# A change to a kernel

A Trainium2 kernel in raw Bass. Each change is traced through the code before it is run; then its result is given, and at the end why.

## The inputs

From the reference program:

~~~python
kernel_name = 'mk_hybrid_d1_jaxref_r8_30f164'
~~~

The reference program's inputs, by name, type and shape:

~~~text
L0_attn_a_x: float32 [8, 256, 128]
L0_attn_a_Qw: float32 [128, 128]
L0_attn_a_Kw: float32 [128, 128]
L0_attn_a_Vw: float32 [128, 128]
L0_attn_b_W_DQ: float32 [64, 8]
L0_attn_b_W_UQ: float32 [8, 64]
L0_attn_b_W_DKV: float32 [128, 8]
L0_attn_b_W_UKV: float32 [16, 128]
L0_attn_b_W_QR: float32 [64, 8]
L0_attn_b_W_KR: float32 [64, 8]
L0_attn_b_W_O: float32 [8, 8]
L0_attn_b_q_norm_w: float32 [8]
L0_attn_b_k_norm_w: float32 [8]
L0_ffn_ln1_g: float32 [128]
L0_ffn_ln1_b: float32 [128]
L0_ffn_ln2_g: float32 [128]
L0_ffn_ln2_b: float32 [128]
L0_ffn_wq: float32 [128, 128]
L0_ffn_bq: float32 [128]
L0_ffn_wk: float32 [128, 128]
L0_ffn_bk: float32 [128]
L0_ffn_wv: float32 [128, 128]
L0_ffn_bv: float32 [128]
L0_ffn_wo: float32 [128, 128]
L0_ffn_bo: float32 [128]
L0_ffn_gate_w: float32 [128, 8]
L0_ffn_gate_b: float32 [8]
L0_ffn_w1: float32 [8, 128, 512]
L0_ffn_b1: float32 [8, 512]
L0_ffn_w2: float32 [8, 512, 128]
L0_ffn_b2: float32 [8, 128]
~~~

## The kernel

This version passes the check below. Parts that the changes do not touch are left out, as marked.

~~~python
from contextlib import ExitStack
import concourse.bass as bass
from concourse import mybir
F32 = mybir.dt.float32
BF16 = mybir.dt.bfloat16
I32 = mybir.dt.int32
ALU = mybir.AluOpType
ACT = mybir.ActivationFunctionType
AX_X = mybir.AxisListType.X
P = 128
B, S = 8, 256
T = B * S
NT = T // P
CH = 512
NC = T // CH
H, DH = 16, 8
E, F = 8, 512
# ... lines 18 to 28 stand in the diff
NEG = -1e30
ONES16 = 0x3F803F80
HEAD_SCALE = DH ** -0.5
PB = P * S
QPARTS = 5
GC = 8 * DH + 8
def at_least(eng, sem, count):
    if isinstance(count, int) and count <= 0:
        return
    eng.wait_ge(sem, count)
def hybrid_block_kernel(nc, a, out):
    ctx = ExitStack()
    with ctx:
        ctx.enter_context(nc.allow_non_contiguous_dma("small weights are laid out on load"))
        def sb(name, shape, dt=F32):
            return ctx.enter_context(nc.sbuf_tensor(name, shape, dt))
        def sems(prefix, names):
            each = {n: ctx.enter_context(nc.semaphore(prefix + "_" + n)) for n in names.split()}
            return each
        q_parts = nc.dram_tensor("q_parts", (B, QPARTS, P * S), BF16, kind="Internal")
        k_parts = nc.dram_tensor("k_parts", (B, 3, P * S), BF16, kind="Internal")
        hat_rows = [nc.dram_tensor(f"hat_rows{i}", (T, 2 * P), F32, kind="Internal") for i in range(2)]
        moe_out = nc.dram_tensor("moe_out", (T, P), F32, kind="Internal")
        X = sb("X", [P, T])
        HAT = sb("HAT", [P, T])
        UV = sb("UV", [P, 2 * T])
        U, V = UV[:, 0:T], UV[:, T:2 * T]
        XT = sb("XT", [P, T])
        QP = sb("QP", [P, 3 * T], BF16)
        KP = sb("KP", [P, 3 * T], BF16)
        QS = sb("QS", [P, SLOTS * SLOT], BF16)
        KS = sb("KS", [P, SLOTS * SLOT], BF16)
        VP = sb("VP", [P, 2 * H * 32])
        PR = sb("PR", [P, 8 * CH])
        OT = sb("OT", [P, S])
        OTOK = sb("OTOK", [P, S])
        RC = sb("RC", [P, S])
        RES, RES2 = (sb(n, [P, 2 * CH]) for n in ("RES", "RES2"))
        MN = sb("MN", [P, 2 * 2 * 8])
        MHL = sb("MHL", [P, 2 * 2 * 16], BF16)
        MT = sb("MT", [16, 2 * S], BF16)
        W1 = sb("W1", [P, E * F])
        W2 = sb("W2", [P, E * F])
        B1C = sb("B1C", [P, E * FC])
        B2R = sb("B2R", [P, E * P])
        wa = {n: sb("a_" + n, [P, P]) for n in ("Qw", "Kw", "Vw")}
        WN = RES[:, 0:2 * P]
        WQ, WK, WV, WO = (sb(n, [P, P]) for n in ("WQ", "WK", "WV", "WO"))
        GW = sb("GW", [P, E])
        GBR = sb("GBR", [P, E])
        BVR = sb("BVR", [P, P])
        BOR = sb("BOR", [P, P])
        COLS = sb("COLS", [P, 8])
        BQ, BK, G1, BE1, G2, BE2, QNW, KNW = (COLS[:, i:i + 1] for i in range(8))
        EPS = sb("EPS", [P, 3])
        TABLE = sb("TABLE", [P, 2])
        BDQK = sb("BDQK", [P, 2 * P])
        BDQ, BDK = BDQK[:, 0:P], BDQK[:, P:2 * P]
        BDG, BDV, BDO = (sb(n, [P, P]) for n in ("BDG", "BDV", "BDO"))
        SMALL = sb("SMALL", [P, 64])
        IDF = sb("IDF", [P, P])
        IDB = sb("IDB", [P, P], BF16)
        MSK = sb("MSK", [P, 2 * P], BF16)
        TRI = sb("TRI", [P, P], BF16)
        ONB = sb("ONB", [P, P], BF16)
        SELT = sb("SELT", [P, GC])
        BLK = sb("BLK", [P, P])
        BLKP = sb("BLKP", [P, P])
        BLKO = sb("BLKO", [P, P])
        REV = sb("REV", [P, E1])
        UPTO = sb("UPTO", [P, E * E])
        J128 = sb("J128", [P, NT])
        I24 = sb("I24", [P, NR])
        IOTA = sb("IOTA", [P, P])
        COL = sb("COL", [P, 1])
        ST = sb("ST", [P, NT * 6])
        tok = {n: sb("t_" + n, [P, NT]) for n in ("a", "b", "mean", "var", "std", "rstd", "c", "rt", "nm", "rs")}
        R = {n: RES[:, i * P:(i + 1) * P] for i, n in enumerate(("lg", "eq", "hw", "slot"))}
        HOTB = sb("HOTB", [P, NT * E], BF16)
        G9 = sb("G9", [P, NT * E1], BF16)
# ... lines 109 to 113 left out
        CMP = RC[:, 0:NR * (E - 1)]
        CMPU = RES[:, 4 * P:4 * P + NR * (E - 1)]
        EXF, TAF = (sb(n, [P, NR]) for n in ("EXF", "TAF"))
        EXI = sb("EXI", [P, NR], I32)
        TAU = sb("TAU", [P, NR], I32)
# ... lines 119 to 122 left out
        OWN = sb("OWN", [P, NR])
# ... lines 124 to 132 left out
        XST, YS, W1S, MIDT = ([PR[:, o + i * w:o + (i + 1) * w] for i in range(n)]
                              for o, w, n in ((0, P, 2), (2 * P, P, NY), ((NY + 2) * P, F, 2), ((NY + 10) * P, F, 2)))
        XROW = [UV[:, 2 * i * P:(2 * i + 2) * P] for i in range(NT)]
        XS, YROW = ([x[:, h * P:(h + 1) * P] for x in XROW] for h in range(2))
# ... lines 137 to 139 left out
        PAIR1 = KP[:, NT * 2 * NT:NT * 2 * NT + NT * NR]
        B1R = RES2[0:E * FC, 0:P]
        HITF = KP[:, NT * 2 * NT + NT * NR:NT * 3 * NT + NT * NR].rearrange("p (t i) -> p t i", i=NT)
# ... lines 143 to 152 left out
        ffn_names = ("v_var v_std v_hat v_xt_ps v_xt logits hot below prefix experts taus "
                     "tile1 slot1 sums gids pair1 pair_sums x_t x_tb x_k w1 up mid relu down out y xu back0 back1 back2 back3")
# ... lines 155 to 172 left out
        def phase_end(eng, own, k):
            eng.drain().then_inc(own, 1)
            for other in (ph["pe"], ph["act"], ph["dve"], ph["pool"], ph["sp"]):
                if other is not own:
# ... lines 177 to 259 left out
        def transpose_act(act, s, gain=None, bias=None, chunks=range(NC)):
            for c in chunks:
                act.wait_ge(s["xt_ps"], c + 1)
                dst = XT[:, c * CH:(c + 1) * CH]
                if gain is None:
# ... lines 265 to 414 left out
        def next_pe(pe, s, core, b, n):
            if n == 4:
                c = next_chunk(b, 5)
                if c is not None:
# ... lines 419 to 423 left out
                if c is not None:
# ... lines 425 to 429 left out
            if n == 12:
                c = next_chunk(b, 4)
                if c is not None:
# ... lines 433 to 438 left out
                if c is not None:
# ... lines 440 to 442 left out
        def next_out(pe, s, b, u):
            if u == 0:
                c = next_chunk(b, 5)
                if c is not None:
                    pe.wait_ge(s["r2"], 2 * c + 1)
                c = next_chunk(b, 6)
                if c is not None:
                    pe.wait_ge(s["v_ev"], c + 1)
            else:
                c = next_chunk(b, 4)
                if c is not None:
                    pe.wait_ge(s["xt"], c + 1)
                c = next_chunk(b, 5)
                if c is not None:
# ... lines 457 to 459 left out
        def next_act(act, s, b, n):
# ... lines 461 to 467 left out
            if n == 6:
                c = next_chunk(b, 4)
                if c is not None:
# ... lines 471 to 479 left out
                if c is not None:
# ... lines 481 to 487 left out
                if c is not None:
                    act.wait_ge(s["v_ps"], c + 1)
                    act.activation(V[:, c * CH:(c + 1) * CH], bank[5][:, :], ACT.Copy).then_inc(s["v_ev"], 1)
            if n == 10:
                c = next_chunk(b, 5)
                if c is not None:
                    second(c, 0)
            if n == 14:
                c = next_chunk(b, 4)
                if c is not None:
# ... lines 498 to 501 left out
                if c is not None:
                    first_part(c, 1)
            if n == 2:
                c = next_chunk(b, 6)
                if c is not None:
                    second(c, 1)
        def next_dve(dve, s, core, b, n):
# ... lines 509 to 520 left out
            if c is not None:
# ... lines 522 to 560 left out
            if c is not None:
# ... lines 562 to 565 left out
        def next_pool(pool, s, b, r):
# ... lines 567 to 573 left out
            if c is not None and r == 2:
                third(c, 0)
            c = next_chunk(b, 6)
            if c is not None:
# ... lines 578 to 583 left out
            if c is not None:
# ... lines 585 to 593 left out
        def core_pe(pe, s, merged):
# ... lines 595 to 599 left out
            def scores(b, n):
# ... lines 601 to 610 left out
                for qt in range(2):
                    last = pe.matmul(dst[:, qt * S:(qt + 1) * S], QS[0:SHIFT, bass.ds(slot_of(b) + n * S + qt * P, P)],
                                     KS[0:SHIFT, bass.ds(slot_of(b) + n * S, S)], start=True, stop=True)
                last.then_inc(s["scored"], 1)
            def causal_scores(b, g, j):
# ... lines 616 to 620 left out
                for i in range(n):
                    o = slot_of(b) + (first + i) * S
                    pe.matmul(bank[m % 2][:, i * w:(i + 1) * w], QS[0:SHIFT, bass.ds(o + qt * P, P)],
                              KS[0:SHIFT, bass.ds(o, w)], start=i == 0, stop=False)
# ... lines 625 to 627 left out
            def shifted(b, n):
# ... lines 629 to 634 left out
                for kt in range(2):
                    lo = P if causal(b) and kt else 0
                    d = dst[:, kt * S:kt * S + S - lo]
                    last = pe.matmul(d, KS[:, bass.ds(slot_of(b) + n * S + kt * P, P)],
                                     QS[:, bass.ds(slot_of(b) + n * S + lo, S - lo)],
# ... lines 640 to 924 left out
        def core_sp(sp, s, parts, merged):
            batches = 2 * B if merged else B
            def store_next(c):
# ... lines 928 to 931 left out
                sp.dma_start(bass.AP(k_parts, 6 * c * PB, [[S, P], [PB, 6], [1, S]]),
                             KP[:, 6 * c * S:6 * (c + 1) * S].rearrange("p (x s) -> p x s", s=S)).then_inc(stored, 16)
                for b in (2 * c, 2 * c + 1):
                    for first, n in ((0, 3), (3, 2)):
                        sp.dma_start(bass.AP(q_parts, (QPARTS * b + first) * PB, [[S, P], [PB, n], [1, S]]),
                                     QP[:, 3 * b * S:(3 * b + n) * S].rearrange("p (i s) -> p i s", s=S))\
                            .then_inc(stored, 16)
            def store_parts(c):
                sp.wait_ge(s_pre["q_done"], 2 * (c + 1))
                sp.dma_start(bass.AP(k_parts, 6 * c * PB, [[S, P], [PB, 6], [1, S]]),
                             KP[:, 6 * c * S:6 * (c + 1) * S].rearrange("p (x s) -> p x s", s=S)).then_inc(parts[c], 16)
                for b in (2 * c, 2 * c + 1):
                    for first, n in ((0, 3), (3, 2)):
                        sp.dma_start(bass.AP(q_parts, (QPARTS * b + first) * PB, [[S, P], [PB, n], [1, S]]),
                                     QP[:, 3 * b * S:(3 * b + n) * S].rearrange("p (i s) -> p i s", s=S))\
                            .then_inc(parts[c], 16)
            def store_batch(b, stored):
                sp.dma_start(bass.AP(k_parts, 3 * b * PB, [[S, P], [PB, 3], [1, S]]),
                             KP[:, 3 * b * S:3 * (b + 1) * S].rearrange("p (x s) -> p x s", s=S)).then_inc(stored, 16)
                for first, n in ((0, 3), (3, 2)):
                    sp.dma_start(bass.AP(q_parts, (QPARTS * b + first) * PB, [[S, P], [PB, n], [1, S]]),
# ... lines 953 to 966 left out
            def rows_in(b, lo, hi, sem):
                o = slot_of(b)
                for i in range(3):
                    rows = slice(3 * DH * i, 3 * DH * (i + 1))
                    sp.dma_start(QS[rows, o + lo:o + hi],
                                 bass.AP(q_parts, (QPARTS * (b % B) + i) * PB + lo, [[SLOT, 3 * DH], [1, hi - lo]])).then_inc(sem, 16)
                    sp.dma_start(KS[rows, o + lo:o + hi],
                                 bass.AP(k_parts, 3 * (b % B) * PB + lo, [[SLOT, 3 * DH], [1, hi - lo]])).then_inc(sem, 16)
# ... lines 975 to 985 left out
            for b in range(SLOTS, batches):
                load(b)
                if merged:
                    c = next_chunk(b, B - 1)
                    if c is not None:
# ... lines 991 to 1080 left out
        def expert_reg(eng, i):
            return eng.value_load(EXI[0:1, i:i + 1], min_val=0, max_val=E - 1)
        def ffn_post_pe(pe, s, turn, first_layer):
# ... lines 1084 to 1112 left out
            def pair_sums():
                pe.wait_ge(s["pair1"], 1)
                for t in range(NT):
                    last = pe.matmul(bank[5][:, 0:NR], SLOT1[:, t * P:(t + 1) * P],
                                     PAIR1[:, t * NR:(t + 1) * NR], start=(t == 0), stop=(t == NT - 1))
# ... lines 1118 to 1122 left out
            for k in range(NR + 2):
                i = k
                if i < NT:
                    pe.wait_ge(rows[f"in{i}"], 16 * (turn + 1))
                    at_least(pe, s["x_tb"], i - 1)
                    pe.transpose(bank[i % 2][:, 0:P], XS[i], IDF[:, :]).then_inc(s["x_t"], 1)
                i = k - 1
                if 0 <= i < NR:
# ... lines 1131 to 1140 left out
                if 0 <= i < NR:
# ... lines 1142 to 1144 left out
                    for c in range(FC):
                        last = pe.matmul(bank[6 + i % 2][:, 0:P], MIDT[i % 2][:, c * P:(c + 1) * P],
                                         W2[:, bass.ds(e * F + c * P, P)], start=(c == 0), stop=(c == FC - 1))
                    last.then_inc(s["down"], 1)
            pe.wait_ge(s["out"], NR)
            if first_layer:
                pe.wait_ge(s["back0"], 16)
        def ffn_post_act(act, s):
# ... lines 1153 to 1156 left out
            for k in range(NR + 1):
                i = k
                if i < NT:
                    act.wait_ge(s["x_t"], i + 1)
                    act.activation(tile_(XALL, i), bank[i % 2][:, 0:P], ACT.Identity, scale=G2, bias=BE2)\
                        .then_inc(s["x_tb"], 1)
                if i < NR:
                    tau = act.value_load(TAU[0:1, i:i + 1], min_val=0, max_val=NT - 1)
                    act.wait_ge(s["x_tb"], min(i, NT - 1) + 1)
                    at_least(act, s["up"], i - 1)
                    act.activation(XST[i % 2], XALL[:, bass.ds(tau * P, P)], ACT.Copy).then_inc(s["x_k"], 1)
# ... lines 1168 to 1171 left out
        def ffn_post_dve(dve, s, turn, first_layer):
# ... lines 1173 to 1179 left out
            def over_t(row):
                return row.rearrange("p (o e) -> p o e", o=1).to_broadcast([P, NT, E])
# ... lines 1182 to 1184 left out
            hot = te(HOTB[:, :])
            dve_then(dve, dve.tensor_tensor(lg, te(bank[4][:, 0:P]), over_t(GBR[:, :]), ALU.add))
            dve_then(dve, dve.tensor_reduce(out=TOP[:, :], in_=lg, axis=AX_X, op=ALU.max))
            dve_then(dve, dve.tensor_tensor(eq, lg, over_e(TOP[:, :]), ALU.is_equal))
            dve_then(dve, dve.tensor_tensor(eq, eq, over_t(REV[:, 0:E]), ALU.mult))
            dve_then(dve, dve.tensor_reduce(out=TOP[:, :], in_=eq, axis=AX_X, op=ALU.max))
            dve.tensor_tensor(hot, over_e(TOP[:, :]), over_t(REV[:, 0:E]), ALU.is_equal).then_inc(s["hot"], 1)
            dve_then(dve, dve.tensor_tensor(G9[:, :].rearrange("p (t e) -> p t e", e=E1),
                                            TOP[:, :].rearrange("p (t o) -> p t o", o=1).to_broadcast([P, NT, E1]),
                                            REV[:, :].rearrange("p (o e) -> p o e", o=1).to_broadcast([P, NT, E1]),
                                            ALU.is_gt))
            with nc.allow_low_precision(reason="counts of at most 16 tiles"):
                below = dve.tensor_reduce(out=CNT9[:, :], in_=G9[:, :].rearrange("p (t e) -> p e t", e=E1), axis=AX_X,
                                          op=ALU.add)
            below.then_inc(s["below"], 1)
            dve.wait_ge(s["prefix"], 1)
            dve_then(dve, dve.tensor_tensor(sl, te(bank[5][:, 0:P]), hot, ALU.mult))
            dve.tensor_copy(SLSE[:, NT:], bank[5][:, P:P + E1])
            dve_then(dve, dve.tensor_reduce(out=SLSE[:, 0:NT], in_=sl, axis=AX_X, op=ALU.add))
            dve_then(dve, dve.tensor_copy(SLOTI[:, :], SLSE[:, :]))
            dve_then(dve, dve.tensor_scalar(HII[:, :], SLOTI[:, :], 7, None, ALU.arith_shift_right))
            dve_then(dve, dve.tensor_copy(HIF[:, :], HII[:, :]))
            dve_then(dve, dve.scalar_tensor_tensor(out=LOF[:, :], in0=HIF[:, :], scalar=-float(P), in1=SLSE[:, :],
                                                   op0=ALU.mult, op1=ALU.add))
            first, within = HIF[:, NT:NT + E], LOF[:, NT:NT + E]
            hit = TILE1.rearrange("p (t k i) -> p t k i", k=2, i=NT)
            dve.tensor_scalar(RT_["u"][:, :], within, 0.0, None, ALU.is_gt)
            dve_then(dve, dve.tensor_tensor(HITF, HIF[:, 0:NT].rearrange("p (t o) -> p t o", o=1).to_broadcast([P, NT, NT]),
                                            I24[:, 0:NT].rearrange("p (o i) -> p o i", o=1).to_broadcast([P, NT, NT]),
                                            ALU.is_equal))
            dve.tensor_scalar(hit[:, :, 0, :], HITF, COL[:, :], None, ALU.mult)
            dve.tensor_tensor(hit[:, :, 1, :], HITF,
                              J128[:, :].rearrange("p (t o) -> p t o", o=1).to_broadcast([P, NT, NT]),
                              ALU.mult).then_inc(s["tile1"], 1)
            for c in range(NC):
                dve.tensor_tensor(SLOT1[:, c * CH:(c + 1) * CH].rearrange("p (t s) -> p t s", s=P),
                                  LOF[:, 4 * c:4 * c + 4].rearrange("p (t o) -> p t o", o=1).to_broadcast([P, 4, P]),
                                  IOTA[:, :].rearrange("p (o s) -> p o s", o=1).to_broadcast([P, 4, P]),
                                  ALU.is_equal).then_inc(s["slot1"], 1)
            upto = lambda x: x.rearrange("p (e j) -> p e j", j=E)
            dve_then(dve, dve.tensor_tensor(upto(RC[:, 0:E * E]), upto(UPTO[:, :]),
                                            RT_["u"][:, :].rearrange("p (o j) -> p o j", o=1).to_broadcast([P, E, E]),
                                            ALU.mult))
            dve_then(dve, dve.tensor_reduce(out=RT_["w"][:, :], in_=upto(RC[:, 0:E * E]), axis=AX_X, op=ALU.add))
            dve.wait_ge(s["sums"], 1)
            dve.tensor_copy(GIDS[:, :], bank[4][:, 0:NT]).then_inc(s["gids"], 1)
            def by_pair(x):
                return x.rearrange("p (k j) -> p k j", j=E - 1)
            def over_k(row):
                return row.rearrange("p (o j) -> p o j", o=1).to_broadcast([P, NR, E - 1])
            dve_then(dve, dve.tensor_tensor(RT_["c"][:, :], first, RT_["w"][:, :], ALU.add))
            dve_then(dve, dve.tensor_tensor(by_pair(CMP), over_k(RT_["c"][:, 1:E]),
                                            I24[:, :].rearrange("p (k o) -> p k o", o=1).to_broadcast([P, NR, E - 1]),
                                            ALU.is_le))
            dve.tensor_tensor(by_pair(CMPU), by_pair(CMP), over_k(RT_["u"][:, 1:E]), ALU.mult)
            dve_then(dve, dve.tensor_reduce(out=EXF[:, :], in_=by_pair(CMP), axis=AX_X, op=ALU.add))
            dve.tensor_copy(EXI[:, :], EXF[:, :]).then_inc(s["experts"], 1)
            dve_then(dve, dve.tensor_reduce(out=TAF[:, :], in_=by_pair(CMPU), axis=AX_X, op=ALU.add))
            dve_then(dve, dve.tensor_tensor(TAF[:, :], I24[:, :], TAF[:, :], ALU.subtract))
            dve.tensor_scalar(TAU[:, :], TAF[:, :], float(NT - 1), None, ALU.min).then_inc(s["taus"], 1)
            dve.wait_ge(s["experts"], 1)
            if first_layer:
                dve.wait_ge(ld["moe"], 48)
            expert = [expert_reg(dve, i) for i in range(2)]
            def first_weights(i):
                at_least(dve, s["up"], i - 1)
                dve.tensor_copy(W1S[i % 2], W1[:, bass.ds(expert[i] * F, F)]).then_inc(s["w1"], 1)
            first_weights(0)
            first_weights(1)
            dve_then(dve, dve.tensor_tensor(hw, hot, over_t(RT_["w"][:, :]), ALU.mult))
            dve_then(dve, dve.tensor_reduce(out=KAP[:, :], in_=hw, axis=AX_X, op=ALU.add))
            dve_then(dve, dve.tensor_tensor(KAP[:, :], KAP[:, :], HIF[:, 0:NT], ALU.add))
            dve.tensor_tensor(PAIR1.rearrange("p (t i) -> p t i", i=NR),
                              KAP[:, :].rearrange("p (t o) -> p t o", o=1).to_broadcast([P, NT, NR]),
                              I24[:, :].rearrange("p (o i) -> p o i", o=1).to_broadcast([P, NT, NR]),
                              ALU.is_equal).then_inc(s["pair1"], 1)
            def own_rows():
                dve.wait_ge(s["pair_sums"], 1)
                dve_then(dve, dve.tensor_copy(OWN[:, :], bank[5][:, 0:NR]))
            def evict(i):
# ... lines 1265 to 1275 stand in the diff
                i = k - 1
                if i < NR:
                    dve.wait_ge(s["up"], i + 1)
                    at_least(dve, s["down"], i - 1)
                    bias = B1C[:, bass.ds(expert[i] * FC, FC)].rearrange("p (c o) -> p c o", o=1)
                    dve.tensor_tensor(MIDT[i % 2].rearrange("p (c t) -> p c t", t=P),
                                      bank[2 + i % 2][:, :].rearrange("p (c t) -> p c t", t=P),
                                      bias.to_broadcast([P, FC, P]), ALU.add).then_inc(s["mid"], 1)
                i = k + 1
                if i < NR:
                    expert.append(expert_reg(dve, i))
# ... lines 1287 to 1301 stand in the diff
                pool.wait_ge(s["y"], i + E)
                pool.indirect_dma_start(bass.AP(dst, 0, [[P, T], [1, P]]),
                                        bass.IndirectOffsetOnAxis(GIDS[:, i:i + 1], 0), YROW[i], None)\
                    .then_inc(rows["out"], 16)
        def ffn_post_sp(sp, s, turn, hr, last_layer):
            def store(src, half, c):
                sp.dma_start(bass.AP(hr, 2 * c * CH * P + half * P, [[2 * P, P], [2 * P * P, CH // P], [1, P]]),
                             src[:, c * CH:(c + 1) * CH].rearrange("p (t c) -> p t c", c=P)).then_inc(rows["stored"], 16)
            sp.wait_ge(s["xu"], EARLY // 4)
            for c in range(EARLY // 4):
                store(X, 1, c)
            for c in range(NC):
                sp.wait_ge(s["v_hat"], 4 * c + 4)
                store(HAT, 0, c)
            sp.wait_ge(s["xu"], NC)
            store(X, 1, NC - 1)
            sp.wait_ge(rows["stored"], 32 * NC * (turn + 1))
            sp.wait_ge(rows["out"], 16 * NT * (turn + 1))
            if not last_layer:
                for c in range(NC):
                    sp.dma_start(X[:, c * CH:(c + 1) * CH].rearrange("p (t c) -> p t c", c=P),
                                 bass.AP(moe_out, c * CH * P, [[P, P], [P * P, CH // P], [1, P]])).then_inc(s[f"back{c}"], 16)
        def b_small_pe(pe):
            pe.wait_ge(prep["repeated"], 1)
            pe.matmul(bank[7][:, 0:P], TWS[0:64, 0:P], TWS[0:64, P:2 * P], start=True, stop=True)
            pe.matmul(bank[7][:, P:2 * P], TWS[:, 2 * P:3 * P], TWS[:, 3 * P:4 * P], start=True, stop=True)
            pe.matmul(bank[7][:, 2 * P:3 * P], TWS[0:64, 4 * P:5 * P], TWS[0:64, 5 * P:6 * P], start=True, stop=True)
            pe.matmul(bank[7][:, 3 * P:4 * P], TWS[:, 2 * P:3 * P], TWS[:, 6 * P:7 * P], start=True, stop=True)\
                .then_inc(prep["product"], 1)
        GROUPS = NT // 2
        QKB, VB, TB = (7, 0, 3), (1, 2), (4, 3, 2, 4)
        def b_pre_pe(pe, s):
            def x_turned(c):
                pe.wait_ge(s["hat"], 4 * c + 4)
                if c == NC - 1:
                    pe.wait_ge(s["r2"], 1)
                for i in range(4):
                    last = pe.transpose(bank[TB[c]][:, i * P:(i + 1) * P], hat_(4 * c + i), IDF[:, :])
                last.then_inc(s["xt_ps"], 1)
            def queries_keys(g):
                c = g // 2
                pe.wait_ge(s["xt"], c + 1)
                at_least(pe, s["scaled"], g - 2)
                for i in range(2):
                    last = pe.matmul(bank[QKB[g % 3]][:, i * S:(i + 1) * S], tile_(XT, 2 * g + i), BDQK[:, :],
                                     start=True, stop=True)
                last.then_inc(s["qk_ps"], 1)
            def products(g):
                queries_keys(g)
                half_values(g)
            def half_values(g):
                c = g // 2
                if g % 2 == 0:
                    at_least(pe, s["v_ev"], c - 1)
                if g == 2:
                    pe.wait_ge(s["xt"], 3)
                for i in range(2):
                    o = (2 * (g % 2) + i) * P
                    last = pe.matmul(bank[VB[c % 2]][:, o:o + P], tile_(XT, 2 * g + i), BDV[:, :],
                                     start=True, stop=True)
                if g % 2:
                    last.then_inc(s["v_ps"], 1)
            warm(pe, WARM)
            x_turned(0)
            products(0)
            products(1)
            x_turned(1)
            queries_keys(2)
            b_pre_turn(pe, s, 0)
            x_turned(2)
            b_pre_turn(pe, s, 1)
            half_values(2)
            products(3)
            products(4)
            x_turned(3)
            for g in range(5, GROUPS):
                products(g)
                b_pre_turn(pe, s, g - 3)
            b_pre_turn(pe, s, GROUPS - 3)
        def b_pre_turn(pe, s, g):
# ... lines 1382 to 1560 left out
        def _(sp):
            for sem, t, n in ((ld["x"], 0, 4), (ld["x_rest"], 4, NT - 4)):
                sp.dma_start(tile_(X, t, n).rearrange("p (t c) -> p t c", c=P),
                             bass.AP(a["x"].tensor, t * P * P, [[P, P], [P * P, n], [1, P]])).then_inc(sem, 16)
            for n in ("Qw", "Kw", "Vw"):
                sp.dma_start(wa[n][:, :], a[n]).then_inc(ld["wa"], 16)
            def column(dst, name, dims, first=0):
                sp.dma_start(dst, bass.AP(a[name].tensor, first, dims)).then_inc(ld["small"], 16)
            def repeated(dst, name, n, sem):
                sp.dma_start(dst, bass.AP(a[name].tensor, 0, [[0, P], [1, n]])).then_inc(sem, 16)
            for dst, name in ((WN[:, 0:P], "wq"), (WN[:, P:2 * P], "wk"), (WV[:, :], "wv")):
                sp.dma_start(dst, a[name]).then_inc(ld["ffn"], 16)
            sp.dma_start(B1R, bass.AP(a["b1"].tensor, 0, [[P, E * FC], [1, P]])).then_inc(ld["b1"], 16)
            for g in range(2):
                sp.dma_start(WO[64 * g:64 * g + 64, :],
                             bass.AP(a["wo"].tensor, 16 * g * P, [[32 * P, 4], [P, 16], [1, P]])).then_inc(ld["ffn"], 16)
# ... lines 1577 to 1595 left out
            sp.dma_start(W1[:, :].rearrange("p (e f) -> p e f", f=F),
                         bass.AP(a["w1"].tensor, 0, [[F, P], [P * F, E], [1, F]])).then_inc(ld["moe"], 16)
            sp.dma_start(W2[:, :].rearrange("p (g n) -> p g n", n=P),
                         bass.AP(a["w2"].tensor, 0, [[P, P], [P * P, E * FC], [1, P]])).then_inc(ld["moe"], 16)
# ... lines 1600 to 1617 left out
        def _(pool):
# ... lines 1619 to 1651 left out
            done(pool.iota(I24[:, :], [[1, NR]], base=0, channel_multiplier=0, allow_small_or_imprecise_dtypes=True))
# ... lines 1653 to 1765 left out
~~~

## The check

Each version is built for the chip and then run in the instruction-level simulator with its race detector on. The run must end, and the outputs must be finite and agree with the reference within bounds. A version can fail by a data race, a semaphore race, a deadlock, NaN or inf, wrong values, a read of memory that it has not written, or a refusal by the build. The simulator fills memory that was never written with NaN and refuses most reads of bytes that still belong to an earlier tile. The race detector takes semaphore waits and drains, with what follows from them, as order. Queue order serves between TensorE's matmuls and transposes, except in the row-tile case below; on another engine it does not order a compute instruction's write after an earlier compute instruction's read, whatever the distance. It also counts as data races, when nothing orders them, two engines on one PSUM bank and 32-partition quadrant, reads included; two matmuls from different row tiles of one tiling mode into one bank and quadrant; and two Pool instructions in which different Q7 cores both read or both write the same 16 partitions, the cores being counted from each operand's start partition. A wait on an engine's compute instruction covers its earlier compute instructions. Most reads of SBUF or PSUM bytes last written under another tensor's name are refused, padding included.

## Change 1, to the kernel above

~~~diff
--- before.py
+++ after.py
@@ -18,11 +18,12 @@
 FC = F // P
 NR = NT + E - 1
 SHIFT = P - 2
-NY = 2
+NY = 3
 E1 = E + 1
 WARM = 16
 DENSE = 12
 SLOTS = 3
+AHEAD = 4
 SLOT = H * S
 LN_EPS = 1e-5
 RMS_EPS = 1.1920929e-07
@@ -1265,11 +1266,12 @@
                 dve.wait_ge(s["down"], i + 1)
                 dve.tensor_tensor(YS[i % NY], bank[6 + i % 2][:, 0:P], B2R[:, bass.ds(expert[i] * P, P)], ALU.add)\
                     .then_inc(s["out"], 1)
-            def add_own(i):
-                tau = dve.value_load(TAU[0:1, i:i + 1], min_val=0, max_val=NT - 1)
+            def tile_reg(i):
+                return dve.value_load(TAU[0:1, i:i + 1], min_val=0, max_val=NT - 1)
+            def add_own(i, tau):
                 dve.wait_ge(s["out"], i + 1)
                 at_least(dve, s["y"], i)
-                row = UV[:, bass.ds(tau * (2 * P) + P, P)]
+                row = YROW[NT - 1] if tau is None else UV[:, bass.ds(tau * (2 * P) + P, P)]
                 dve.scalar_tensor_tensor(out=row, in0=YS[i % NY], scalar=OWN[:, i:i + 1], in1=row,
                                          op0=ALU.mult, op1=ALU.add).then_inc(s["y"], 1)
             for k in range(1, NR + 2):
@@ -1287,15 +1289,22 @@
                     first_weights(i)
                 if k == 2:
                     own_rows()
-                if k >= 3:
-                    add_own(k - 3)
+                if 3 <= k <= NR:
+                    tau = tile_reg(k - 3)
+                if k == NR:
+                    next_tau = tile_reg(k - 2)
                 if k >= 2:
                     evict(k - 2)
-            add_own(NR - 1)
+                if 3 <= k <= NR:
+                    add_own(k - 3, tau)
+                if k == NR:
+                    add_own(k - 2, next_tau)
+            add_own(NR - 1, None)
         def ffn_post_pool(pool, s, turn, hr, dst):
             pool.wait_ge(rows["stored"], 32 * NC * (turn + 1))
             pool.wait_ge(s["gids"], 1)
             for i in range(NT):
+                at_least(pool, s["x_t"], i - AHEAD + 1)
                 pool.indirect_dma_start(XROW[i], None, bass.AP(hr, 0, [[2 * P, T], [1, 2 * P]]),
                                         bass.IndirectOffsetOnAxis(GIDS[:, i:i + 1], 0)).then_inc(rows[f"in{i}"], 16)
             for i in range(NT):
~~~

### Trace

1. The hunks in order.
 - Constants: `NY` goes from 2 to 3 and `AHEAD = 4` appears. `NY` sizes `YS` and shifts `W1S` and `MIDT` inside `PR`, and it is the modulus in `evict` and `add_own`.
 - `add_own`: the register load of `TAU` moves out into `tile_reg`, and `tau is None` selects the static row `YROW[NT - 1]`.
 - The DVE loop: `evict(k - 2)` now precedes `add_own(k - 3)`. At `k == NR` two loads are made, and `add_own(k - 2)` runs as well. The last call is `add_own(NR - 1, None)`.
 - Pool: each gather first has `at_least(pool, s["x_t"], i - AHEAD + 1)`.

2. Does `PR` still hold the layout? `XST` is 0..2P and `YS` is 2P..5P. `W1S` starts at (NY+2)P = 5P and takes two of F = 4P, so it ends at 13P. `MIDT` starts at (NY+10)P = 13P and ends at 21P = 2688 columns. `PR` has 8*CH = 4096 columns, so no list overlaps another and none runs off the end. SBUF use does not grow. Some alias definitions are left out, so other names on 20P..21P cannot be excluded from print, and none is shown there.

3. Who writes the new bytes first? `YS[2]` is written whole by `evict(2)` before `add_own(2)` reads it behind `dve.wait_ge(s["out"], i + 1)`. `W1S` is written whole by `first_weights`, and `MIDT` by the `mid` add over FC*P = 512 columns. All are views of the same tensor `PR`, so no other tensor's name is involved.

4. Loop trips, with NT = 16, E = 8, NR = 23 and k running 1..24.
 - k=2: `own_rows`, `evict(0)`.
 - k=3: load tau 0, `evict(1)`, `add_own(0)`.
 - k=4: `evict(2)`, `add_own(1)`.
 - k=12: `evict(10)`, `add_own(9)`.
 - k=23: loads for 20 and 21, `evict(21)`, `add_own(20)`, `add_own(21)`.
 - k=24: `evict(22)`. After the loop: `add_own(22)`.
 Every index 0..22 is evicted once and added once, and each add follows its evict. No unset `tau` is used, because load and use share the condition `3 <= k <= NR`.

5. Can `evict(i)` overwrite a `YS` slot still being read? `evict` itself waits only for `down`, and DVE queue order does not order a write after an earlier read. Slot i%3 was last read by `add_own(i-3)`. Before `evict(i)` the queue holds `add_own(i-2)`, whose `at_least(dve, s["y"], i)` asks for y >= i-2. That count means adds 0..i-3 completed. For i=3, `add_own(1)` waits y >= 1, so add 0 is done. For i=10, `add_own(8)` waits y >= 8, so add 7 is done. For i=21, `add_own(19)` waits y >= 19, so add 18 is done. For i=22 the last preceding add is 21, which waits y >= 21, covering add 19. Three slots are exactly what the new order needs.

6. Is read-after-write within DVE covered? `add_own(i)` waits `out` >= i+1 for `YS` and y >= i for the residual row that the previous add may have written. `add_own(21)` right after `add_own(20)` at k=23 waits y >= 21. `OWN` is made at k=2 under `dve_then`, whose body is left out.

7. Are the `TAU` loads still after the write? At k=3 the load stands before any add, as the old load did: after `own_rows` of k=2. That function waits on `pair_sums`, fed by PE after `pair1`, a later DVE instruction than the `TAU` write. A wait on an engine's compute instruction covers its earlier compute instructions, so `TAU` is complete. The early load of index 21 reads the same finished table.

8. Is `YROW[NT - 1]` really the row for pair 22? `TAF` becomes k minus the sum over seven columns (E-1) of `CMPU`, each 0 or 1. At k=22 the sum is at most 7, so the difference is at least 15. `TAU` takes the minimum with NT-1 = 15, hence 15 for any routing. `YROW[15]` is `UV[:, 15*2P + P : 16*2P]`, identical to the dynamic slice with tau=15. It is a plain fp32 SBUF operand that `scalar_tensor_tensor` may use.

9. Could the static row collide with the gather of `XROW[15]`? PE waits `rows["in15"]` before transpose 15, and `down` 23 comes later on PE. `evict(22)` waits for it and `add_own(22)` waits `out`. The chain closes that. For earlier rows tau <= i, and PE waits for `in{i}` in trip i, before `down` of pair i.

10. Does the Pool throttle deadlock? For i = 0..3 the count is <= 0 and nothing is waited for. For i=4 it is x_t >= 1; for i=9, x_t >= 6; for i=15, x_t >= 12. Transpose j needs `in{j}` and x_tb >= j-1. Gather 15 needs transposes 0..11, whose gathers 0..11 were issued already; gather i always needs transpose i-4, four gathers behind. In between, PE trips need `up`/`down` work, which uses DVE weights and ACT copies. ACT copies pair i after `x_tb` of min(i,15)+1, tiles PE has already transposed. Printed DVE waits in the loop name `up`, `down`, `out`, `y` and `pair_sums`, none of them fed by a later gather. Lines 1131 to 1144 are partly left out; the printed waits give no cycle.

11. Is the `x_t` wait a semaphore race? PE is its printed incrementer, once per transpose, so the count is monotone, and 12 of 16 suffices. The `s` counts are not scaled by `turn`, in line with `s["y"]` and `s["gids"]`, which Pool already waits on. Any reset code is left out.

12. Does swapping evict and add stall PE or Pool? Evicting earlier raises `out` earlier, which can only help PE. The `down` wait in `evict(k-2)` needs nothing from `add_own(k-3)`. Pool's scatters wait y >= i+8, reaching 23 for i=15; y reaches 23 after `add_own(22)`. PSUM banks 6 and 7 keep the same readers and waits.

13. Registers: dynamic loads of tau fall from 23 to 22, while two are held at k=23. The allocator's handling of held values is not printed.

14. Weighing: no fault was found. The riskiest access is the `YS[i % NY]` write in `evict`, now ahead of the preceding add; it is closed by `at_least(dve, s["y"], i)` in `add_own(i-2)` together with three slots. The fixed last row is closed by the `ALU.min` with NT-1. The forecast is that the version passes.

Verdict before the run: it passes the check (chance of passing: 88 in 100).

### Result

The version passed the check. It also gave the right result on a Trainium2 chip.

## Why change 1 passed

A near version failed with a data race:

~~~text
RaceCondition: Single-core race (core 0)
WRITE(PR) without proper synchronization with prior op READ(PR) which is DVE instruction #454, but this WRITE is only synchronized with DVE instructions through #451.
Prior Instruction I-5149 : DVE TensorScalarPtr out=[dt.float32@UV_set:R[DVE_tmp_5147][[4096, 128], [1, 128]]] in=[dt.float32@PR_set+256:[[4096, 128], [1, 128]], dt.float32@OWN_set:[[23, 128], [1, 1]], dt.float32@UV_set:R[DVE_tmp_5147][[4096, 128], [1, 128]]] op0=AluOpType.mult reverse0=False op1=AluOpType.add reverse1=False apply_transpose=False is_tensor_scalar_addr=False is_scalar_tensor_tensor=True is_tensor_tensor_scan=False negate_second_output=False  update:S[e_y]++1
[cut]
~~~

From that version to this one:

~~~diff
--- before.py
+++ after.py
@@ -19,5 +19,5 @@
 NR = NT + E - 1
 SHIFT = P - 2
-NY = 2
+NY = 3
 E1 = E + 1
 WARM = 16
~~~

The new order puts `evict(k - 2)` ahead of `add_own(k - 3, tau)`, so the write most easily broken is `evict(i)` into `YS[i % NY]`. The rule comes from the check: on DVE, queue order does not order a write after an earlier read. `evict` waits only on `s["down"]`. The last add before it is `add_own(i-2)`, whose `at_least(dve, s["y"], i)` proves only adds 0..i-3 finished. With `NY = 3` the slot's previous reader is add i-3, so it is covered, at i=22 too, where add 21 precedes it.

The near version had `NY = 2`, so the previous reader was add i-2 itself, issued but not known complete. Its message names that reader: a `TensorScalarPtr` with input at `PR_set+256`, which is 2P, `YS[0]`, and update `S[e_y]++1`. The write was synchronized only through #451, short of #454. The message as printed does not show the writer; likely it is `evict` two pairs later.

The kernel before the change ran `add_own(k - 3)` before `evict(k - 2)`. There add i-1 had waited for y >= i-1, which covers add i-2, and two slots sufficed.

The trace in hindsight. Step 5 decided it: it counts the y value known before each `evict` and finds that three slots are exactly what the new order needs. The near version's race confirms the count, since one slot fewer leaves add i-2 uncovered. Step 10 rested partly on left-out lines for the PE and ACT waits, and step 13 left the register allocator open; the pass settles for the simulator that neither the throttle nor the held registers break this build, and the chip run gave the right result.

To carry over. When a change moves a buffer's write ahead of a read on the same DVE queue, recount which earlier read the last preceding wait proves complete, and check that the number of slots reaches back to that read.
